# A change to a kernel

A Trainium2 kernel in raw Bass. Each change is traced through the code before it is run; then its result is given, and at the end why.

## The inputs

The reference program's inputs, by name, type and shape:

~~~text
x: float32 [4, 512, 256]
ctx_768: float32 [4, 64, 192]
L0_attn_Wq: float32 [256, 256]
L0_attn_Wk: float32 [256, 256]
L0_attn_Wv: float32 [256, 256]
L0_attn_Wo: float32 [256, 256]
L0_xattn_Wq: float32 [256, 1024]
L0_xattn_Wk: float32 [192, 1024]
L0_xattn_Wv: float32 [192, 1024]
L0_xattn_Wo: float32 [1024, 256]
L0_xattn_bo: float32 [256]
L0_ffn_router_w: float32 [8, 256]
L0_ffn_router_b: float32 [8]
L0_ffn_experts_inter: float32 [7, 256, 1024]
L0_ffn_experts_out: float32 [7, 1024, 256]
L1_attn_Wq: float32 [256, 256]
L1_attn_bq: float32 [256]
L1_attn_Wk: float32 [256, 256]
L1_attn_bk: float32 [256]
L1_attn_Wv: float32 [256, 256]
L1_attn_bv: float32 [256]
L1_attn_Wo: float32 [256, 256]
L1_attn_bo: float32 [256]
L1_xattn_Wq: float32 [256, 256]
L1_xattn_bq: float32 [256]
L1_xattn_Wkv: float32 [512, 192]
L1_xattn_bkv: float32 [512]
L1_xattn_Wo: float32 [256, 256]
L1_xattn_bo: float32 [256]
L1_ffn_wg: float32 [256, 8]
L1_ffn_w1: float32 [8, 256, 1024]
L1_ffn_b1: float32 [8, 1024]
L1_ffn_w2: float32 [8, 1024, 256]
L1_ffn_b2: float32 [8, 256]
L2_attn_W_in: float32 [1024, 256]
L2_attn_conv_w: float32 [512, 1, 4]
L2_attn_conv_b: float32 [512]
L2_attn_W_x: float32 [33, 512]
L2_attn_W_dt: float32 [512, 1]
L2_attn_b_dt: float32 [512]
L2_attn_A_log: float32 [16]
L2_attn_D_param: float32 [512]
L2_attn_W_out: float32 [256, 512]
L2_attn_ln_g: float32 [512]
L2_attn_ln_b: float32 [512]
L2_xattn_g_x: float32 [256]
L2_xattn_b_x: float32 [256]
L2_xattn_g_c: float32 [192]
L2_xattn_b_c: float32 [192]
L2_xattn_Wq: float32 [256, 1024]
L2_xattn_Wk: float32 [192, 1024]
L2_xattn_Wv: float32 [192, 1024]
L2_xattn_Wo: float32 [1024, 256]
L2_ffn_w_gate: float32 [768, 256]
L2_ffn_w_up: float32 [768, 256]
L2_ffn_w_down: float32 [256, 768]
L3_attn_A: float32 [64, 64]
L3_attn_B: float32 [64, 256]
L3_attn_C: float32 [256, 64]
L3_attn_gamma: float32 [256]
L3_attn_beta: float32 [256]
L3_xattn_Wq: float32 [256, 256]
L3_xattn_bq: float32 [256]
L3_xattn_Wk: float32 [192, 256]
L3_xattn_bk: float32 [256]
L3_xattn_Wv: float32 [192, 256]
L3_xattn_bv: float32 [256]
L3_xattn_Wo: float32 [256, 256]
L3_xattn_bo: float32 [256]
L3_ffn_w_gate: float32 [256, 8]
L3_ffn_w_expert: float32 [256, 256]
L3_ffn_b_expert: float32 [256]
~~~

## The kernel

This version passes the check below. Parts that the changes do not touch are left out, as marked.

~~~python
from contextlib import ExitStack
import concourse.bass as bass
from concourse import mybir
F32 = mybir.dt.float32
BF16 = mybir.dt.bfloat16
I32 = mybir.dt.int32
U32 = mybir.dt.uint32
ACT = mybir.ActivationFunctionType
ALU = mybir.AluOpType
AX = mybir.AxisListType.X
P = 128
BATCH, SEQ, DM = 4, 512, 256
TOK = BATCH * SEQ
TILES = TOK // P
QT = SEQ // P
KC = DM // P
HEADS = 16
BANK = 512
NBLK = TOK // BANK
LN_EPS = 1e-5
class Scope:
# ... lines 22 to 28 left out
    def __exit__(self, *a):
# ... lines 30 to 32 left out
        elif self.sems:
# ... lines 34 to 36 left out
    def sb(self, name, shape, dt=F32):
        return self.stack.enter_context(self.nc.sbuf_tensor(f"{self.prefix}_{name}", list(shape), dt))
    def ps(self, name, shape, dt=F32):
        return self.stack.enter_context(self.nc.psum_tensor(f"{self.prefix}_{name}", list(shape), dt))
    def sem(self, name):
        self.sems.append(self.nc.alloc_semaphore(f"{self.prefix}_{name}"))
        return self.sems[-1]
    def block(self):
        return self.nc.Block()
class Chain:
    def __init__(self, eng, sem, base=0):
        self.eng, self.sem, self.base, self.n = eng, sem, base, 0
    def step(self, ins):
        self.n += 1
        ins.then_inc(self.sem, 1)
        self.eng.wait_ge(self.sem, self.base + self.n)
def setup_constants(nc, S, c):
    c["ident"] = S.sb("ident", [P, P])
    c["ones"] = S.sb("ones", [P, P])
    made = S.sem("const_made")
    with S.block() as block:
        @block.gpsimd
        def _(pool):
            nc.gpsimd.memset(c["ident"][:], 0.0).then_inc(made, 1)
            nc.gpsimd.memset(c["ones"][:], 1.0).then_inc(made, 1)
            pool.wait_ge(made, 2)
            nc.gpsimd.affine_select(out=c["ident"][:], in_=c["ident"][:], compare_op=ALU.not_equal, fill=1.0,
                                    base=0, pattern=[[-1, P]], channel_multiplier=1).then_inc(made, 1)
            pool.wait_ge(made, 3)
# ... lines 66 to 74 left out
def issue_loads(nc, block, loads, loaded):
    @block.sync
    def _(sp):
        for dst, src in loads[0::2]:
            sp.dma_start(dst, src).then_inc(loaded[0], 16)
        if loads:
            sp.wait_ge(loaded[0], 16 * len(loads[0::2]))
    def from_act(act):
        for dst, src in loads[1::2]:
            act.dma_start(dst, src).then_inc(loaded[1], 16)
    return from_act
def turn_blocks(nc, pe, groups, pt, ident, loads, loaded, tr_ready, copied):
# ... lines 87 to 91 left out
    for g, group in enumerate(groups):
        if g >= WBANKS:
            n = len(copied)
            pe.wait_ge(copied[g % n], (g - WBANKS) // n + 1)
        for j, (dst, src) in enumerate(group):
            r, n = src.shape[0], src.shape[1]
            ins = nc.tensor.transpose(pt[0:n, g % WBANKS, j, 0:r], src, ident[0:r, 0:r])
        ins.then_inc(tr_ready, 1)
def copy_blocks(eng, copy, groups, pt, tr_ready, copied, first, stride):
    for g in range(first, len(groups), stride):
        eng.wait_ge(tr_ready, g + 1)
        for j, (dst, src) in enumerate(groups[g]):
# ... lines 104 to 109 stand in the diff
    groups = [jobs[j:j + 4] for j in range(0, len(jobs), 4)]
    if "norm" in c:
        normalise(nc, c, *c.pop("norm"), loads, groups)
        return
    with Scope(nc, name) as T:
        pt = T.ps("wt", [P, WBANKS, 4, P])
        loaded, tr_ready = [T.sem("loaded_sp"), T.sem("loaded_act")], T.sem("tr_ready")
        copied = [T.sem("act_copied"), T.sem("dve_copied")]
        with T.block() as block:
            from_act = issue_loads(nc, block, loads, loaded)
            @block.tensor
            def _(pe):
                turn_blocks(nc, pe, groups, pt, c["ident"], loads, loaded, tr_ready, copied)
            @block.scalar
            def _(act):
                from_act(act)
                copy_blocks(act, nc.scalar.copy, groups, pt, tr_ready, copied[0], 0, 2)
                if loads[1::2]:
                    act.wait_ge(loaded[1], 16 * len(loads[1::2]))
            @block.vector
            def _(dve):
                copy_blocks(dve, nc.vector.tensor_copy, groups, pt, tr_ready, copied[1], 1, 2)
def normalise(nc, c, name, affine, loads, groups):
    x, xn, xnT, ident = c["x"], c["xn"], c["xnT"], c["ident"]
    rounds = 1 if affine is None else 2
    with Scope(nc, name) as S:
# ... lines 136 to 141 left out
        var_ready, std_ready, step = S.sem("var_ready"), S.sem("std_ready"), S.sem("step")
# ... lines 143 to 146 left out
        with S.block() as block:
            from_act = issue_loads(nc, block, loads, loaded)
            def copy_turned(eng, copy, half):
                for g in range(half, TILES // 2, 2):
                    eng.wait_ge(tr_ready, g + 1)
                    for kc in range(KC):
                        ins = copy(xnT[:, kc, g * 2 * P:(g + 1) * 2 * P], pt[:, g % 4, 2 * kc:2 * kc + 2, :])
                    ins.then_inc(tr_copied[half], 1)
            @block.vector
            def _(dve):
                ch = Chain(dve, step)
                for r in range(rounds):
                    src = x if r == 0 else xn
# ... lines 160 to 173 left out
                if affine:
# ... lines 175 to 177 left out
                    nc.vector.tensor_tensor(xn[:], xn[:], gb[:, None, 1, :].to_broadcast([P, TILES, DM]), ALU.add).then_inc(xn_ready, TILES)
# ... lines 179 to 200 left out
HD = DM // HEADS
GH = 4
HP = 32
# ... lines 204 to 219 left out
def self_attention(nc, name, c, wts, given, window):
    x, xn, xnT = c["x"], c["xn"], c["xnT"]
# ... lines 222 to 228 left out
    W = SPAN if window else SEQ
# ... lines 230 to 235 left out
    with Scope(nc, name) as S:
# ... lines 237 to 239 left out
        wo = S.sb("wo", [P, KC, DM])
        bqk = S.sb("bqk", [P, 2 * KC]) if given else None
        bvb = S.sb("bvb", [P, DM]) if given else None
        bob = S.sb("bob", [P, DM]) if given else None
        with Scope(nc, name + "w") as R:
            loads, jobs = [], []
# ... lines 246 to 271 left out
        rden = S.sb("rden", [P, 2, QT, GH])
        o_n = S.sb("o_n", [P, 2, QT, DM])
        onT = S.sb("onT", [P, KC, SEQ])
        pT = xn[:].rearrange("p t n -> p (t n)").rearrange("p (u w) -> p u w", w=SEQ)
        s1, s2 = S.ps("s1", [P, 3, BANK]), S.ps("s2", [P, 2, BANK])
        o_ps = S.ps("o_ps", [P, BANK])
        m_ps = S.ps("m_ps", [P, 2, BANK])
        A, B = Bank(S, "bank_a"), Bank(S, "bank_b")
# ... lines 280 to 373 left out
                        ins = nc.tensor.transpose(m_ps[:, 1, q * P:(q + 1) * P], o_raw[:, s % 2, q * P:(q + 1) * P], c["ident"][:])
# ... lines 375 to 380 left out
                            ins = nc.tensor.transpose(m_ps[:, at, q * P:(q + 1) * P], o_n[:, b % 2, q, k * P:(k + 1) * P], c["ident"][:])
# ... lines 382 to 488 left out
                def add(b):
                    for half, (bank, at) in enumerate(((A, 0), (B, 1))):
                        dve.wait_ge(bank.ready, y_at[b, half])
                        tiles = x[:, b * QT + 2 * half:b * QT + 2 * half + 2, :]
                        V.tensor_tensor(tiles, tiles, m_ps[:, at, :].rearrange("p (t n) -> p t n", n=DM), ALU.add).then_inc(bank.free, 1)
                V.tensor_copy(identb[:], c["ident"][:]).then_inc(cleared, 1)
# ... lines 495 to 557 left out
                def copy_out(s):
                    act.wait_ge(pv_done, (s + 1) * QT)
                    if s >= 2:
                        act.wait_ge(B.ready, turn_at[s - 2])
                    E.copy(o_raw[:, s % 2, :], o_ps[:]).then_inc(o_copied, 1)
# ... lines 563 to 685 left out
CTX, CD = 64, 192
CTOK = BATCH * CTX
CT = CTOK // P
CK = ((0, P), (P, CD - P))
HK = HEADS * CTX
def cross_attention(nc, name, c, wts, dh, out_in=False, norm_ctx=False, clamp=None):
    x, xnT, ident, ones = c["x"], c["xnT"], c["ident"], c["ones"]
    inner = HEADS * dh
    NC = inner // P
    HC = P // dh
    bq, bo = wts.get("bq"), wts.get("bo")
    kv_biased = "bk" in wts or "bkv" in wts
    with Scope(nc, name) as S:
# ... lines 699 to 702 left out
        bob = S.sb("bob", [P, DM]) if bo is not None else None
        guarded = clamp is not None
        flag = S.sb("flag", [P, 1], I32) if guarded else None
        with Scope(nc, name + "p") as W:
            wqT = W.sb("wqT", [P, NC, DM])
            wo = W.sb("wo", [P, NC, DM])
            wkv = W.sb("wkv", [P, 2, 2, inner])
            ctxT = W.sb("ctxT", [P, 2, CTOK])
            kvT = W.sb("kvT", [P, 2, NC, CTOK])
            ctx = W.sb("ctx", [P, CT, CD])
            heads = W.sb("heads", [P, HC])
# ... lines 714 to 716 left out
            made = W.sem("made")
# ... lines 718 to 732 left out
                    rawo = R.sb("rawo", [P, KC, DM])
# ... lines 734 to 776 left out
                    step, var_ready, std_ready = R.sem("step"), R.sem("var_ready"), R.sem("std_ready")
# ... lines 778 to 793 left out
                        def _(act):
                            act.wait_ge(var_ready, 1)
                            nc.scalar.activation(tmp[:], tmp[:], ACT.Sqrt).then_inc(std_ready, 1)
# ... lines 797 to 822 left out
            with Scope(nc, name + "g") as R:
# ... lines 824 to 831 left out
                    sums, isnan = R.sb("sums", [P, 2 * BATCH + 1]), R.sb("isnan", [P, 2 * BATCH + 1])
# ... lines 833 to 842 left out
                with R.block() as block:
                    @block.gpsimd
                    def _(pool):
                        for b in range(BATCH):
                            if b >= 2:
                                pool.wait_ge(vo_ready, b - 1)
                            diagonal(nc.gpsimd, b, 1).then_inc(v_diag_ready, 1)
# ... lines 850 to 915 left out
                    def _(act):
                        for b in range(BATCH):
                            act.wait_ge(vo_ready, b + 1)
                            nc.scalar.copy(vo[:, b].rearrange("p j n -> p (j n)"), vo_ps[:].rearrange("p a b n -> p (a b n)")).then_inc(vo_copied, 1)
                            if guarded:
# ... lines 921 to 924 left out
                                nc.scalar.activation(junk[:], qk[:, b].rearrange("p k n -> p (k n)"), ACT.Identity,
                                                     accum_out=sums[:, b:b + 1]).then_inc(summed, 1)
                                act.wait_ge(summed, 2 * b + 1)
                                nc.scalar.activation(junk[0:1, 0:HK], brow[0:1, b, :], ACT.Identity,
                                                     accum_out=sums[0:1, BATCH + b:BATCH + b + 1]).then_inc(summed, 1)
        s_ps = S.ps("s_ps", [P, 2, HK])
        t_ps = S.ps("t_ps", [P, HK])
        y_ps = S.ps("y_ps", [P, BANK])
        x_now = S.sb("x_now", [P, QT, KC, P])
        shifted = S.sb("shifted", [P, 2, HEADS, CTX])
        probs = S.sb("probs", [P, 2, HEADS, CTX])
        probsT = S.sb("probsT", [P, 2, HK])
        negmax = S.sb("negmax", [P, 2, HEADS])
# ... lines 938 to 954 left out
        def run(eng, program, if_nan=False):
# ... lines 956 to 958 left out
            found = eng.value_load(flag[0:1, 0:1], min_val=0, max_val=1)
            with eng.If(found != 0 if if_nan else found == 0):
                program()
        with S.block() as block:
# ... lines 963 to 978 left out
            def _(pe):
                def program():
                    pe.sem_inc(pT_ready, 2)
                    def scores(b, q, t):
# ... lines 983 to 1011 left out
            def _(dve):
                def program():
                    dve.sem_inc(y_added, 1)
                    dve.sem_inc(shifted_ready, 2)
                    SHIFT_STEPS = 1 + (clamp is not None)
                    def shift(b, q, t):
                        ch = Chain(dve, shift_step, t * SHIFT_STEPS)
                        dve.wait_ge(scores_ready, t + 1)
                        src = s_ps[:, q % 2].rearrange("p (h k) -> p h k", k=CTX)
                        if clamp:
                            ch.step(nc.vector.tensor_scalar(clamped[:, q % 2], src, clamp, -clamp, ALU.min, ALU.max))
                            src = clamped[:, q % 2]
# ... lines 1024 to 1026 left out
                        nc.vector.tensor_tensor(shifted[:, q % 2], src, negmax[:, q % 2, :, None].to_broadcast([P, HEADS, CTX]),
                                                ALU.add).then_inc(shifted_ready, 1)
                    def finish(b, q, t):
                        dve.wait_ge(exp_ready, t + 1)
                        Chain(dve, finish_step, t).step(nc.vector.tensor_reduce(rsum[:, q % 2], shifted[:, q % 2], AX, ALU.add))
                        nc.vector.reciprocal(rsum[:, q % 2], rsum[:, q % 2]).then_inc(sum_ready, 1)
                    def body(b, q, t, left):
# ... lines 1034 to 1039 left out
                        dve.wait_ge(y_ready, t + 1)
                        nc.vector.tensor_tensor(x[:, t, :], x[:, t, :], y_ps[:, 0:DM], ALU.add).then_inc(y_added, 1)
# ... lines 1042 to 1047 left out
            def _(act):
                def program():
                    act.sem_inc(pT_copied, 1)
                    def exp(b, q, t):
                        act.wait_ge(shifted_ready, t + 3)
                        nc.scalar.activation(shifted[:, q % 2], shifted[:, q % 2], ACT.Exp).then_inc(exp_ready, 1)
                    def body(b, q, t, left):
                        act.wait_ge(pT_ready, t + 3)
                        nc.scalar.copy(probsT[:, q % 2], t_ps[:]).then_inc(pT_copied, 1)
# ... lines 1057 to 1061 left out
                run(act, program)
        if guarded:
            share = S.sb("share", [P, P])
            share_ready, mean_ready, mean_added, bias_added = (S.sem(n) for n in ("share_ready", "mean_ready", "mean_added", "bias_added"))
            with S.block() as block:
                @block.tensor
                def _(pe):
                    def program():
                        pe.wait_ge(share_ready, 1)
                        for b in range(BATCH):
                            if b:
                                pe.wait_ge(mean_added, b)
                            for j in range(HK // P):
                                ins = nc.tensor.matmul(y_ps[:, 0:DM], share[:], vo[:, b, j, :], start=j == 0, stop=j == HK // P - 1)
                            ins.then_inc(mean_ready, 1)
                    run(pe, program, True)
                @block.vector
                def _(dve):
                    def program():
                        nc.vector.memset(share[:], 1.0 / CTX).then_inc(share_ready, 1)
                        nc.vector.tensor_tensor(x[:], x[:], bob[:, None, :].to_broadcast([P, TILES, DM]), ALU.add).then_inc(bias_added, 1)
                        dve.wait_ge(bias_added, 1)
                        for b in range(BATCH):
# ... lines 1085 to 1090 stand in the diff
def route(nc, S, name, c, gate_w, gate_b, transposed, choices, capacity, dropped_expert=None):
    xnT, ident, ones = c["xnT"], c["ident"], c["ones"]
    T3 = [P, TILES, NE]
    res = {n: [S.sb(f"{n}{j}", [P, TILES]) for j in range(choices)] for n in ("weight", "keep", "slot")}
    with Scope(nc, name) as R:
        wg = R.sb("wg", [P, KC, NE])
        loads, jobs = [], []
        if transposed:
            raw = R.sb("raw", [NE, DM])
            loads.append((raw[:], gate_w))
            jobs = [(wg[:, k, :], raw[:, k * P:(k + 1) * P]) for k in range(KC)]
        else:
            loads.append((wg[:], gate_w.rearrange("(k p) e -> p k e", p=P)))
        bias = None
        if gate_b is not None:
            bias = R.sb("bias", [P, NE])
            loads.append((bias[:], gate_b[None, :].to_broadcast([P, NE])))
        prepare(nc, name + "t", c, loads, jobs)
        lg_ps = R.ps("lg_ps", [P, BANK])
        pos_ps = R.ps("pos_ps", [P, BANK])
        tot_ps = R.ps("tot_ps", [P, BANK])
# ... lines 1112 to 1116 left out
        before = R.sb("before", [P, P])
        lg_ready, shifted_ready, exp_ready, mask_ready, counts_ready, step, made = (R.sem(n) for n in (
# ... lines 1119 to 1123 left out
        with R.block() as block:
            @block.gpsimd
            def _(pool):
                nc.gpsimd.iota(number[:], pattern=[[1, NE]], base=0, channel_multiplier=0,
                               allow_small_or_imprecise_dtypes=True).then_inc(made, 1)
                nc.gpsimd.memset(before[:], 1.0).then_inc(made, 1)
                pool.wait_ge(made, 2)
                nc.gpsimd.affine_select(out=before[:], in_=before[:], compare_op=ALU.is_ge, fill=0.0, base=-1,
                                        pattern=[[1, P]], channel_multiplier=-1).then_inc(made, 1)
            @block.tensor
            def _(pe):
# ... lines 1135 to 1139 left out
                pe.wait_ge(made, 3)
# ... lines 1141 to 1143 left out
                nc.tensor.matmul(tot_ps[:, 0:TILES * NE], ones[:], flat, start=True, stop=True).then_inc(counts_ready, 1)
            @block.scalar
            def _(act):
                act.wait_ge(shifted_ready, 1)
                nc.scalar.activation(probs[:], logits[:], ACT.Exp).then_inc(exp_ready, 1)
            @block.vector
            def _(dve):
# ... lines 1151 to 1159 left out
                v.tensor_tensor(logits[:], logits[:], per_tile(small), ALU.subtract).then_inc(shifted_ready, 1)
                dve.wait_ge(exp_ready, 1)
# ... lines 1162 to 1188 left out
                src, dst = sums_a, sums_b
                for d in (1, 2, 4, 8):
                    ch.step(v.tensor_copy(dst[:, 0:d, :], src[:, 0:d, :]))
                    ch.step(v.tensor_tensor(dst[:, d:, :], src[:, d:, :], src[:, 0:TILES - d, :], ALU.add))
                    src, dst = dst, src
# ... lines 1194 to 1219 left out
def gated_linear(nc, name, c, wts, capacity):
    x, xnT = c["x"], c["xnT"]
    with Scope(nc, name) as S:
# ... lines 1223 to 1228 left out
        y_ready, y_read, step = S.sem("y_ready"), S.sem("y_read"), S.sem("step")
# ... lines 1230 to 1250 left out
def mixture(nc, name, c, wts, n_exp, choices, disp, eout, filled):
    x, xn, ident, ones = c["x"], c["xn"], c["ident"], c["ones"]
    cap = TOK // NE
    CTL = cap // P
    HID = 1024
    HC = HID // P
# ... lines 1257 to 1261 left out
        S.noop = S.sb("noop", [P, TILES]) if l0 else None
# ... lines 1263 to 1290 left out
        t_ps = S.ps("t_ps", [P, KC, cap])
# ... lines 1292 to 1442 left out
def quantised_ffn(nc, name, c, wts):
    x, xn, xnT, ident, ones = c["x"], c["xn"], c["xnT"], c["ident"], c["ones"]
    FF = 768
    FC = FF // P
# ... lines 1447 to 1459 left out
            step = R.sem("step")
# ... lines 1461 to 1493 left out
         y_ready, y_added) = (S.sem(n) for n in ("step", "peak_ready", "row_ps_ready", "row_ready", "all_ready", "x_quantised", "ff_ready",
                                                 "ff_copied", "rounded", "sig_ready", "o_ready", "y_ready", "y_added"))
# ... lines 1496 to 1613 left out
def state_space(nc, name, c, wts):
    x, xn, xnT, ident = c["x"], c["xn"], c["xnT"], c["ident"]
    NS = 64
    ROUNDS = 9
    with Scope(nc, name) as S:
# ... lines 1619 to 1626 left out
                def _(dve):
                    nc.vector.memset(bT[:], 0.0)
                    nc.vector.memset(pw[:], 0.0)
# ... lines 1630 to 1636 left out
        X = S.sb("X", [P, 2, SEQ])
# ... lines 1638 to 1640 left out
        u_ready, added, p_ready, p_copied, y_ready, y_free = (S.sem(n) for n in ("u_ready", "added", "p_ready", "p_copied", "y_ready", "y_free"))
# ... lines 1642 to 1686 left out
        base = S.sb("base", [P, TILES, DM])
        low = S.sb("low", [P, TILES, DM])
        finite = S.sb("finite", [P, TILES, DM], I32)
        step, var_ready, std_ready = S.sem("step"), S.sem("var_ready"), S.sem("std_ready")
# ... lines 1691 to 1713 left out
            def _(act):
                act.wait_ge(var_ready, 1)
                nc.scalar.activation(tmp[:], tmp[:], ACT.Sqrt).then_inc(std_ready, 1)
def selective_scan(nc, name, c, wts):
    x, xn, xnT, ident, ones = c["x"], c["xn"], c["xnT"], c["ident"], c["ones"]
# ... lines 1719 to 1721 left out
    with Scope(nc, name) as S:
# ... lines 1723 to 1727 left out
        A = S.sb("A", [P, NST])
        sel = S.sb("sel", [P, 2 * NST, P], BF16)
        hmax = S.sb("hmax", [P, BATCH * NST * 2 + 1])
        flag_f, flag = S.sb("flag_f", [P, 2]), S.sb("flag", [P, 1], I32)
        with Scope(nc, name + "w") as R:
            raw_in, raw_out, raw_x = R.sb("raw_in", [P, 8, DM]), R.sb("raw_out", [P, KC, DI]), R.sb("raw_x", [NX, DI])
            made, a_ready = R.sem("made"), R.sem("a_ready")
# ... lines 1735 to 1748 left out
                def _(pool):
                    ch = Chain(pool, made)
                    ch.step(nc.gpsimd.memset(sel[:], 0.0))
                    for n in range(3):
                        ch.step(nc.gpsimd.affine_select(out=sel[:], in_=sel[:], compare_op=ALU.not_equal, fill=1.0, base=-2 * NST * n,
                                                        pattern=[[-1, 2 * NST], [0, P]], channel_multiplier=1))
                @block.vector
                def _(dve):
                    nc.vector.memset(hmax[:], 0.0)
                    nc.vector.tensor_scalar(A[:], A[:], 5.0, None, ALU.min).then_inc(a_ready, 1)
                    dve.wait_ge(a_ready, 2)
                    nc.vector.tensor_scalar(A[:], A[:], -1.0, None, ALU.mult)
                @block.scalar
                def _(act):
                    act.wait_ge(a_ready, 1)
                    nc.scalar.activation(A[:], A[:], ACT.Exp).then_inc(a_ready, 1)
# ... lines 1765 to 1775 left out
            def _(dve):
                nc.vector.memset(T["xd3"][:], 0.0)
# ... lines 1778 to 1780 left out
            step, summed, bad = F.sem("step"), F.sem("summed"), F.sem("bad")
# ... lines 1782 to 1793 left out
                def _(pe):
                    pe.wait_ge(bad, 1)
                    nc.tensor.matmul(b_ps[:, 0, 0:1], ones[:], flag_f[:, 1:2], start=True, stop=True).then_inc(summed, 1)
# ... lines 1797 to 1800 left out
            def _(dve):
                nc.vector.tensor_tensor(x[:], x[:], xn[:], ALU.add)
def scan_pass(F, name, nc, c, T, ps, w, hmax, gate_dram, dims, flag):
    def run(eng, program):
        if flag is None:
            program()
            return
        with eng.If(eng.value_load(flag[0:1, 0:1], min_val=0, max_val=1) != 0):
            program()
    for part, block in (("i", scan_inputs), ("r", scan_states if flag is not None else scan_fast), ("o", scan_outputs if flag is not None else scan_close)):
# ... lines 1811 to 1813 left out
    xnT = c["xnT"]
# ... lines 1815 to 1853 left out
                nc.tensor.matmul(b_ps[:, 0, :], c["ones"][NX - 1:NX, :], xd[NX - 1:NX, :], start=True, stop=True).then_inc(dt_ps_ready, 1)
# ... lines 1855 to 1867 left out
            def program():
                pe.sem_inc(pre_ready, 1)
                batches(pe, first, both, last)
# ... lines 1871 to 1929 left out
            def program():
                step = Chain(dve, split_done)
                step.step(V.memset(xc, 0.0))
                batches(dve, first, both, last)
# ... lines 1934 to 1961 left out
            def program():
                act.sem_inc(z_stored, 16)
                batches(act, first, both, softplus_tail)
            run(act, program)
        @block.sync
        def _(sp):
            def program():
                with sp.Fori(0, BATCH) as b:
                    sp.wait_ge(z_done, b * C4 + C4)
                    sp.dma_start(gate_dram[bass.ds(b, 1)].rearrange("b p c t -> p (b c) t"), gate).then_inc(z_stored, 16)
                sp.wait_ge(z_stored, 16 * BATCH + 16)
            run(sp, program)
def scan_states(G, nc, c, T, ps, w, hmax, gate_dram, dims, exact, run):
    ident = c["ident"]
# ... lines 1976 to 2083 left out
    ident, xn = c["ident"], c["xn"]
    winT, wxT, woutT, cols, conv_w, A, sel = w
    acc, b_ps, t_ps = ps
# ... lines 2087 to 2182 left out
        def _(pool):
            for i in range(N):
                pool.wait_ge(w_ready, i + 1)
                nc.gpsimd.tensor_scalar(wd[:, i % 3], wd[:, i % 3], 10.0, -10.0, ALU.min, ALU.max).then_inc(clipped, 1)
                pool.wait_ge(dA_made, i + 1)
                nc.gpsimd.memset(dA[:, i % 2, :, 0:1], 0.0).then_inc(dA_ready, 1)
# ... lines 2189 to 2196 left out
            def weigh(i, tb):
                b, n, r = i // NST, i % NST, turn_use(i, tb)
                act.wait_ge(t_ready, r + 1)
                if i:
                    act.wait_ge(acc_done, QT * (i - 1) + tb + 1)
                E.activation(hCT[:, tb, :], t_ps[:, r % 2, :], ACT.Copy, scale=ct[:, b % 2, tb, n:n + 1]).then_inc(hC_ready, 1)
# ... lines 2203 to 2207 left out
            def copy_out(b):
                act.wait_ge(acc_done, QT * NST * (b + 1))
                act.wait_ge(dtu_ready, b + 1)
                E.copy(dt_all[:, b], acc[:]).then_inc(y_copied, 1)
# ... lines 2212 to 2230 left out
    xn, ident = c["xn"], c["ident"]
    winT, wxT, woutT, cols, conv_w, A, sel = w
    yT, d_ps, _ = ps
# ... lines 2234 to 2239 left out
    step, var_ready, std_ready, stats_ready, skip_ready, normed, yT_ready, mixed, gated, delta_ready, delta_copied, gate_even = (G.sem(n) for n in (
        "step", "var_ready", "std_ready", "stats_ready", "skip_ready", "normed", "yT_ready", "mixed", "gated", "delta_ready", "delta_copied", "gate_even"))
# ... lines 2242 to 2305 left out
            def copy_out(b):
                for half in range(2):
                    act.wait_ge(delta_ready, 2 * b + half + 1)
                    t = b * QT + 2 * half
                    E.copy(xn[:, t:t + 2, :], d_ps[:, half, :].rearrange("p (t n) -> p t n", n=DM)).then_inc(delta_copied, 1)
# ... lines 2311 to 2323 left out
        def _(sp):
            for b in range(BATCH):
                if b >= 2:
                    sp.wait_ge(gated, b - 1)
                sp.dma_start(gate[:, b % 2], gate_dram[b]).then_inc((gate_even, gate_odd)[b % 2], 16)
def scan_outputs(G, nc, c, T, ps, w, hmax, gate_dram, dims, exact, run):
    xn, ones = c["xn"], c["ones"]
# ... lines 2331 to 2349 left out
    with G.block() as block:
# ... lines 2351 to 2380 left out
            def program():
                pe.sem_inc(centred, 1)
                batches(pe, first, both, project)
# ... lines 2384 to 2419 left out
            def program():
                dve.sem_inc(v_ready, 1)
                dve.sem_inc(delta_ready, 1)
                batches(dve, first, both, finish)
            run(dve, program)
        @block.scalar
        def _(act):
            E = nc.scalar
# ... lines 2428 to 2436 left out
            def copy_out(b):
                for q in range(QT):
                    act.wait_ge(delta_ready, b * QT + (q + 2))
                    E.copy(xn[:, b * QT + q, :], big[:, q, 0:DM]).then_inc(delta_copied, 1)
# ... lines 2441 to 2447 left out
            def program():
                act.sem_inc(delta_copied, 4)
                batches(act, first, both, copy_out)
            run(act, program)
        @block.sync
        def _(sp):
            def program():
                sp.dma_start(gate[:, 0], gate_dram[0]).then_inc(gate_in, 16)
                with sp.Fori(1, BATCH) as b:
                    sp.wait_ge(yf_ready, b)
                    sp.dma_start(gate[:, 0], gate_dram[bass.ds(b, 1)].rearrange("b p c t -> p (b c) t")).then_inc(gate_in, 16)
            run(sp, program)
EXP_M20 = 2.0611536224385579e-09
EXP_70 = 2.2e30
def zero_fill_slots(nc, S, c):
# ... lines 2463 to 2469 left out
    with S.block() as block:
        @block.vector
        def _(dve):
            nc.vector.memset(zeros[:], 0.0).then_inc(zeroed, 1)
        @block.scalar
        def _(act):
            act.wait_ge(zeroed, 1)
            for n in range(2):
                disp, _, filled = c[f"moe{n}"]
                act.dma_start(disp.rearrange("(t p) d -> p t d", p=P),
                              zeros[:, None, :].to_broadcast([P, disp.shape[0] // P, DM])).then_inc(filled, 16)
def decoder_kernel(nc, w, out, first=0, last=12):
    c = {}
    def of(prefix):
        return {n[len(prefix):]: ap for n, ap in w.items() if n.startswith(prefix)}
    def stage(n):
        return first <= n < last
    with Scope(nc, "g") as S:
        c["x"] = S.sb("x", [P, TILES, DM])
        c["xn"] = S.sb("xn", [P, TILES, DM])
        c["xnT"] = S.sb("xnT", [P, KC, TOK])
# ... lines 2491 to 2494 left out
        c["ctx_dram"] = w["ctx_768"].rearrange("b k c -> (b k) c").rearrange("(t p) c -> p t c", p=P)
# ... lines 2496 to 2498 left out
            def _(sp):
                for q in range(4):
                    sp.dma_start(c["x"][:, 4 * q:4 * q + 4, :], x_dram[:, 4 * q:4 * q + 4, :]).then_inc(x_loaded, 16)
                sp.wait_ge(x_loaded, 64)
        if stage(0):
            c["norm"] = ("l0a", None)
            self_attention(nc, "l0at", c, of("L0_attn_"), given=False, window=True)
        if stage(1):
            c["norm"] = ("l0b", None)
            cross_attention(nc, "l0x", c, of("L0_xattn_"), dh=64)
        if stage(2):
            c["norm"] = ("l0c", None)
            mixture(nc, "l0f", c, of("L0_ffn_"), 7, 2, *c["moe0"])
        if stage(3):
            c["norm"] = ("l1a", None)
# ... lines 2514 to 2520 stand in the diff
        if stage(6):
            c["norm"] = ("l2a", None)
            selective_scan(nc, "l2s", c, of("L2_attn_"))
        if stage(7):
            l2x = of("L2_xattn_")
            c["norm"] = ("l2b", (l2x["g_x"], l2x["b_x"]))
            cross_attention(nc, "l2x", c, l2x, dh=64, norm_ctx=True)
        if stage(8):
            c["norm"] = ("l2c", None)
            quantised_ffn(nc, "l2f", c, of("L2_ffn_"))
        if stage(9):
            c["norm"] = ("l3a", None)
# ... lines 2533 to 2539 stand in the diff
        with S.block() as block:
            @block.sync
            def _(sp):
                for q in range(4):
                    sp.dma_start(out_dram[:, 4 * q:4 * q + 4, :], c["x"][:, 4 * q:4 * q + 4, :]).then_inc(x_stored, 16)
                sp.wait_ge(x_stored, 64)
                for n in range(2):
                    sp.wait_ge(c[f"moe{n}"][2], 16)
_OUTS = [((4, 512, 256), "float32")]
def kernel(**inputs):
    import numpy as _np
# ... lines 2551 to 2555 left out
    for name, value in inputs.items():
        a = _np.ascontiguousarray(value)
        arrays[f"in_{name}_dram"] = a
        args[name] = nc.dram_tensor(f"in_{name}_dram", a.shape, _mybir.dt.from_np(a.dtype), kind="ExternalInput").ap()
    shape, dtype = _OUTS[0]
    out = nc.dram_tensor("out_0_dram", shape, _mybir.dt.from_np(_np.dtype(dtype)), kind="ExternalOutput").ap()
# ... lines 2562 to 2564 left out
~~~

## The check

Each version is built for the chip and then run in the instruction-level simulator with its race detector on. The run must end, and the outputs must be finite and agree with the reference within bounds. A version can fail by a data race, a semaphore race, a deadlock, NaN or inf, wrong values, a read of memory that it has not written, or a refusal by the build. The simulator fills memory that was never written with NaN and refuses most reads of bytes that still belong to an earlier tile.

## Change 1, to the kernel above

~~~diff
--- before.py
+++ after.py
@@ -104,6 +104,8 @@
             ps = pt[0:src.shape[1], g % WBANKS, j, 0:src.shape[0]]
             if len(dst.shape) == 3:
                 ps = ps.rearrange("p (a b) -> p a b", b=dst.shape[2])
+            elif len(dst.shape) == 4:
+                ps = ps.rearrange("p (a b c) -> p a b c", b=dst.shape[2], c=dst.shape[3])
             ins = copy(dst, ps)
         ins.then_inc(copied, 1)
 def prepare(nc, name, c, loads, jobs):
@@ -1085,6 +1087,316 @@
                             dve.wait_ge(mean_ready, b + 1)
                             tiles_b = x[:, b * QT:(b + 1) * QT, :]
                             nc.vector.tensor_tensor(tiles_b, tiles_b, y_ps[:, None, 0:DM].to_broadcast([P, QT, DM]), ALU.add).then_inc(mean_added, 1)
+                    run(dve, program, True)
+def narrow_cross_attention(nc, name, c, wts, out_in=False, clamp=None):
+    x, xnT, ident, ones = c["x"], c["xnT"], c["ident"], c["ones"]
+    D = DM // HEADS
+    HC = P // D
+    NT = TILES
+    V1 = D + 1
+    guarded = clamp is not None
+    bk_row = wts["bkv"].rearrange("(h n w) -> n h w", n=2, w=D)[0:1] if out_in else wts["bk"].rearrange("(o h w) -> o h w", o=1, w=D)
+    bv_row = wts["bkv"].rearrange("(h n w) -> n h w", n=2, w=D)[1:2] if out_in else wts["bv"].rearrange("(o h w) -> o h w", o=1, w=D)
+    with Scope(nc, name) as S:
+        wq, wo = S.sb("wq", [P, KC, DM]), S.sb("wo", [P, KC, DM])
+        wkv = S.sb("wkv", [P, 2, 2, DM])
+        bq, bk = S.sb("bq", [P, KC]), S.sb("bk", [1, HEADS, D])
+        bv, bob = S.sb("bv", [P, HEADS, D]), S.sb("bob", [P, DM])
+        ctxT = S.sb("ctxT", [P, 2, CTOK])
+        flag = S.sb("flag", [P, 1], I32) if guarded else None
+        with Scope(nc, name + "r") as R:
+            ctx = R.sb("ctx", [P, CT, CD])
+            loads, jobs = [(ctx[:], c["ctx_dram"])], []
+            if out_in:
+                rawkv, rawq, rawo = R.sb("rawkv", [P, 4, CD]), R.sb("rawq", [P, KC, DM]), R.sb("rawo", [P, KC, DM])
+                loads += [(rawkv[:], wts["Wkv"].rearrange("(i p) c -> p i c", p=P)), (rawq[:], wts["Wq"].rearrange("(c p) d -> p c d", p=P)),
+                          (rawo[:], wts["Wo"].rearrange("(c p) d -> p c d", p=P))]
+                for i in range(4):
+                    for k, (k0, kn) in enumerate(CK):
+                        jobs.append((wkv[0:kn, k, :, i * 4 * D:(i + 1) * 4 * D].rearrange("p n (h w) -> p h n w", w=D), rawkv[:, i, k0:k0 + kn]))
+                for dst, src in ((wq, rawq), (wo, rawo)):
+                    for k in range(KC):
+                        for o in range(KC):
+                            jobs.append((dst[:, k, o * P:(o + 1) * P], src[:, o, k * P:(k + 1) * P]))
+            else:
+                loads += [(wq[:], wts["Wq"].rearrange("(k p) n -> p k n", p=P)), (wo[:], wts["Wo"].rearrange("(k p) n -> p k n", p=P))]
+                for n, w in enumerate(("Wk", "Wv")):
+                    for k, (k0, kn) in enumerate(CK):
+                        loads.append((wkv[0:kn, k, n, :], wts[w][k0:k0 + kn, :]))
+            loads += [(bq[:], wts["bq"].rearrange("(c p) -> p c", p=P)), (bk[:], bk_row), (bv[:], bv_row.to_broadcast([P, HEADS, D])),
+                      (bob[:], wts["bo"][None, :].to_broadcast([P, DM]))]
+            jobs += [(ctxT[0:kn, k, i * P:(i + 1) * P], ctx[:, i, k0:k0 + kn]) for i in range(CT) for k, (k0, kn) in enumerate(CK)]
+            with nc.allow_non_contiguous_dma(reason="bias vectors by feature"):
+                prepare(nc, name + "t", c, loads, jobs)
+        heads = S.sb("heads", [P, HC])
+        ctxd = S.sb("ctxd", [P, 2, BATCH, 2, CTX])
+        kT = S.sb("kT", [P, KC, CTOK])
+        kd = S.sb("kd", [P, BATCH, KC, HC, CTX])
+        vd = S.sb("vd", [P, BATCH, HEADS, V1])
+        qT = S.sb("qT", [P, KC, TOK])
+        s_ps, t_ps = S.ps("s_ps", [P, 2, HK]), S.ps("t_ps", [P, HK])
+        o_ps, m_ps = S.ps("o_ps", [P, BANK]), S.ps("m_ps", [P, BANK])
+        with Scope(nc, name + "k") as R:
+            (made, k_ready, k_copied, dup_made, v_ready, v_kept, q_ready, q_kept, bo_added, diag_made, cleared, nan_step, nan_found, nan_ready) = (R.sem(n) for n in (
+                "made", "k_ready", "k_copied", "dup_made", "v_ready", "v_kept", "q_ready", "q_kept", "bo_added", "diag_made", "cleared", "nan_step", "nan_found", "nan_ready"))
+            sums, isnan, anynan = (R.sb(n, [P, BATCH * KC + 1]) for n in ("sums", "isnan", "anynan")) if guarded else (None, None, None)
+            ones_row = R.sb("ones_row", [1, CTOK])
+            q_bank = s_ps[:].rearrange("p a (b n) -> p (a b) n", n=BANK)
+            with R.block() as block:
+                @block.gpsimd
+                def _(pool):
+                    G = nc.gpsimd
+                    ch = Chain(pool, made)
+                    ch.step(G.memset(ones_row[:], 1.0))
+                    ch.step(G.memset(heads[:], 1.0))
+                    ch.step(G.affine_select(out=heads[:], in_=heads[:], compare_op=ALU.is_ge, fill=0.0, base=0, pattern=[[-D, HC]], channel_multiplier=1))
+                    ch.step(G.affine_select(out=heads[:], in_=heads[:], compare_op=ALU.is_ge, fill=0.0, base=D - 1, pattern=[[D, HC]], channel_multiplier=-1))
+                    G.tensor_tensor(x[:], x[:], bob[:, None, :].to_broadcast([P, TILES, DM]), ALU.add).then_inc(bo_added, 1)
+                @block.tensor
+                def _(pe):
+                    for o, ps in enumerate((m_ps, o_ps)):
+                        for k, (k0, kn) in enumerate(CK):
+                            nc.tensor.matmul(ps[:, 0:CTOK], wkv[0:kn, k, 0, o * P:(o + 1) * P], ctxT[0:kn, k, :], start=k == 0, stop=False)
+                        if o == 0:
+                            pe.wait_ge(made, 1)
+                        nc.tensor.matmul(ps[:, 0:CTOK], bk[0:1, o * HC:(o + 1) * HC, :].rearrange("o h w -> o (h w)"), ones_row[0:1, :],
+                                         start=False, stop=True).then_inc(k_ready, 1)
+                    for b in range(BATCH):
+                        if b == 1:
+                            pe.wait_ge(dup_made, 2)
+                            for v in range(BATCH):
+                                for k, (k0, kn) in enumerate(CK):
+                                    ins = nc.tensor.matmul(t_ps[:, v * DM:(v + 1) * DM], ctxd[0:kn, k, v].rearrange("p r k -> p (r k)"), wkv[0:kn, k, 1, :],
+                                                           start=k == 0, stop=k == 1)
+                                ins.then_inc(v_ready, 1)
+                        for o in range(KC):
+                            j = b * KC + o
+                            if j >= 4:
+                                pe.wait_ge(q_kept, j - 3)
+                            for k in range(KC):
+                                ins = nc.tensor.matmul(q_bank[:, j % 4, :], wq[:, k, o * P:(o + 1) * P], xnT[:, k, b * SEQ:(b + 1) * SEQ],
+                                                       start=k == 0, stop=k == KC - 1)
+                            ins.then_inc(q_ready, 1)
+                    if guarded:
+                        pe.wait_ge(nan_found, 1)
+                        pe.wait_ge(k_copied, KC)
+                        nc.tensor.matmul(m_ps[:, 0:1], ones[:], anynan[:, 0:1], start=True, stop=True).then_inc(nan_ready, 1)
+                @block.scalar
+                def _(act):
+                    for j in range(BATCH * KC):
+                        b, o = j // KC, j % KC
+                        act.wait_ge(q_ready, j + 1)
+                        if guarded:
+                            if j == 0:
+                                act.wait_ge(cleared, 1)
+                            nc.scalar.activation(qT[:, o, b * SEQ:(b + 1) * SEQ], q_bank[:, j % 4, :], ACT.Identity, bias=bq[:, o:o + 1],
+                                                 accum_out=sums[:, j:j + 1]).then_inc(q_kept, 1)
+                        else:
+                            nc.scalar.activation(qT[:, o, b * SEQ:(b + 1) * SEQ], q_bank[:, j % 4, :], ACT.Identity, bias=bq[:, o:o + 1]).then_inc(q_kept, 1)
+                @block.vector
+                def _(dve):
+                    V = nc.vector
+                    if guarded:
+                        V.memset(sums[:], 0.0).then_inc(cleared, 1)
+                    for k, (k0, kn) in enumerate(CK):
+                        V.tensor_copy(ctxd[0:kn, k], ctxT[0:kn, k].rearrange("p (b k) -> p b k", k=CTX)[:, :, None, :].to_broadcast([kn, BATCH, 2, CTX])).then_inc(dup_made, 1)
+                    V.memset(vd[:], 0.0).then_inc(diag_made, 1)
+                    for o, ps in enumerate((m_ps, o_ps)):
+                        dve.wait_ge(k_ready, o + 1)
+                        V.tensor_scalar(kT[:, o, :], ps[:, 0:CTOK], D ** -0.5, None, ALU.mult).then_inc(k_copied, 1)
+                    dve.wait_ge(made, 4)
+                    dve.wait_ge(k_copied, KC)
+                    for b in range(BATCH):
+                        for o in range(KC):
+                            V.tensor_tensor(kd[:, b, o], kT[:, o, None, b * CTX:(b + 1) * CTX].to_broadcast([P, HC, CTX]),
+                                            heads[:, :, None].to_broadcast([P, HC, CTX]), ALU.mult)
+                    dve.wait_ge(diag_made, 1)
+                    for r in range(2):
+                        at = slice(r * CTX, (r + 1) * CTX)
+                        V.memset(vd[at, :, r::2, D:V1], 1.0)
+                        for b in range(BATCH):
+                            dve.wait_ge(v_ready, b // 2 * 2 + 2)
+                            V.tensor_tensor(vd[at, b, r::2, 0:D], t_ps[at, b * DM:(b + 1) * DM].rearrange("p (h w) -> p h w", w=D)[:, r::2, :],
+                                            bv[at, r::2, :], ALU.add).then_inc(v_kept, 1)
+                    if guarded:
+                        ch = Chain(dve, nan_step)
+                        dve.wait_ge(cleared, 1)
+                        ch.step(V.tensor_reduce(sums[:, BATCH * KC:], kT[:].rearrange("p k n -> p (k n)"), AX, ALU.add))
+                        dve.wait_ge(q_kept, BATCH * KC)
+                        ch.step(V.tensor_tensor(isnan[:], sums[:], sums[:], ALU.not_equal))
+                        V.tensor_reduce(anynan[:, 0:1], isnan[:], AX, ALU.max).then_inc(nan_found, 1)
+                        dve.wait_ge(nan_ready, 1)
+                        V.tensor_scalar(flag[:], m_ps[:, 0:1], 0.5, None, ALU.is_gt)
+        shifted = S.sb("shifted", [P, 3, HEADS, CTX])
+        pT = S.sb("pT", [P, 2, HK])
+        negmax, rden = S.sb("negmax", [P, 2, HEADS]), S.sb("rden", [P, 2, HEADS])
+        o_n, oT = S.sb("o_n", [P, 2, HEADS, D]), S.sb("oT", [P, 2, KC, P])
+        (scores_ready, shift_step, shifted_ready, exp_ready, turned, pT_copied, o_ready, div_step, on_ready, oT_ready, oT_copied, y_ready, y_added) = (S.sem(n) for n in (
+            "scores_ready", "shift_step", "shifted_ready", "exp_ready", "turned", "pT_copied", "o_ready", "div_step", "on_ready", "oT_ready", "oT_copied", "y_ready", "y_added"))
+        def run(eng, program, if_nan=False):
+            if not guarded:
+                program()
+                return
+            found = eng.value_load(flag[0:1, 0:1], min_val=0, max_val=1)
+            with eng.If(found != 0 if if_nan else found == 0):
+                program()
+        with S.block() as block:
+            @block.tensor
+            def _(pe):
+                def scores(t):
+                    if t >= 2:
+                        pe.wait_ge(shifted_ready, t - 1)
+                    for k in range(KC):
+                        ins = nc.tensor.matmul(s_ps[:, t % 2, k * BANK:(k + 1) * BANK], qT[:, k, t * P:(t + 1) * P],
+                                               kd[:, t // QT, k].rearrange("p h k -> p (h k)"), start=True, stop=True)
+                    ins.then_inc(scores_ready, 1)
+                def turn(t):
+                    pe.wait_ge(exp_ready, t + 1)
+                    if t:
+                        pe.wait_ge(pT_copied, t)
+                    for j in range(HK // P):
+                        ins = nc.tensor.transpose(t_ps[:, j * P:(j + 1) * P], shifted[:, t % 3, 2 * j:2 * j + 2, :].rearrange("p h k -> p (h k)"), ident[:])
+                    ins.then_inc(turned, 1)
+                def weigh(t):
+                    pe.wait_ge(pT_copied, t + 1)
+                    if t:
+                        pe.wait_ge(on_ready, t)
+                    for j in range(HK // P):
+                        ins = nc.tensor.matmul(o_ps[:, j * 2 * V1:(j + 1) * 2 * V1], pT[:, t % 2, j * P:(j + 1) * P],
+                                               vd[:, t // QT, 2 * j:2 * j + 2, :].rearrange("p h w -> p (h w)"), start=True, stop=True)
+                    ins.then_inc(o_ready, 1)
+                def turn_out(t):
+                    pe.wait_ge(on_ready, t + 1)
+                    if t:
+                        pe.wait_ge(y_added, t)
+                    for k in range(KC):
+                        ins = nc.tensor.transpose(m_ps[:, k * P:(k + 1) * P], o_n[:, t % 2, k * HC:(k + 1) * HC, :].rearrange("p h w -> p (h w)"), ident[:])
+                    ins.then_inc(oT_ready, 1)
+                def outputs(t):
+                    pe.wait_ge(oT_copied, t + 1)
+                    for k in range(KC):
+                        ins = nc.tensor.matmul(m_ps[:, DM:2 * DM], oT[:, t % 2, k, :], wo[:, k, :], start=k == 0, stop=k == KC - 1)
+                    ins.then_inc(y_ready, 1)
+                def program():
+                    scores(0)
+                    scores(1)
+                    turn(0)
+                    for t in range(NT):
+                        if t + 2 < NT:
+                            scores(t + 2)
+                        if t:
+                            turn_out(t - 1)
+                        if t + 1 < NT:
+                            turn(t + 1)
+                        weigh(t)
+                        if t:
+                            outputs(t - 1)
+                    turn_out(NT - 1)
+                    outputs(NT - 1)
+                run(pe, program)
+            @block.vector
+            def _(dve):
+                V = nc.vector
+                def shift(t):
+                    ch = Chain(dve, shift_step, t * (3 if clamp else 1))
+                    dve.wait_ge(scores_ready, t + 1)
+                    src = s_ps[:, t % 2].rearrange("p (h k) -> p h k", k=CTX)
+                    top = negmax[:, t % 2]
+                    low = top[:, :, None].to_broadcast([P, HEADS, CTX])
+                    ch.step(V.tensor_reduce(top, src, AX, ALU.max, negate=True))
+                    if t >= 3:
+                        dve.wait_ge(turned, t - 2)
+                    if clamp:
+                        ch.step(V.tensor_scalar(top, top, clamp, -clamp, ALU.min, ALU.max))
+                        ch.step(V.scalar_tensor_tensor(out=shifted[:, t % 3], in0=src, scalar=-clamp, in1=low, op0=ALU.max, op1=ALU.add))
+                        V.tensor_scalar(shifted[:, t % 3], shifted[:, t % 3], 0.0, None, ALU.min).then_inc(shifted_ready, 1)
+                    else:
+                        V.tensor_tensor(shifted[:, t % 3], src, low, ALU.add).then_inc(shifted_ready, 1)
+                def divide(t):
+                    dve.wait_ge(o_ready, t + 1)
+                    src = o_ps[:, 0:HEADS * V1].rearrange("p (h w) -> p h w", w=V1)
+                    Chain(dve, div_step, t).step(V.reciprocal(rden[:, t % 2], src[:, :, D]))
+                    if t >= 2:
+                        dve.wait_ge(oT_ready, t - 1)
+                    V.tensor_tensor(o_n[:, t % 2], src[:, :, 0:D], rden[:, t % 2, :, None].to_broadcast([P, HEADS, D]), ALU.mult).then_inc(on_ready, 1)
+                def add(t):
+                    dve.wait_ge(y_ready, t + 1)
+                    V.tensor_tensor(x[:, t, :], x[:, t, :], m_ps[:, DM:2 * DM], ALU.add).then_inc(y_added, 1)
+                def program():
+                    shift(0)
+                    shift(1)
+                    for t in range(NT):
+                        if t + 2 < NT:
+                            shift(t + 2)
+                        divide(t)
+                        if t:
+                            add(t - 1)
+                    add(NT - 1)
+                run(dve, program)
+            @block.scalar
+            def _(act):
+                E = nc.scalar
+                def exp(t):
+                    act.wait_ge(shifted_ready, t + 1)
+                    E.activation(shifted[:, t % 3], shifted[:, t % 3], ACT.Exp).then_inc(exp_ready, 1)
+                def copy_turned(t):
+                    act.wait_ge(turned, t + 1)
+                    if t >= 2:
+                        act.wait_ge(o_ready, t - 1)
+                    E.copy(pT[:, t % 2, :], t_ps[:]).then_inc(pT_copied, 1)
+                def copy_out(t):
+                    act.wait_ge(oT_ready, t + 1)
+                    if t >= 2:
+                        act.wait_ge(y_ready, t - 1)
+                    E.copy(oT[:, t % 2].rearrange("p k t -> p (k t)"), m_ps[:, 0:DM]).then_inc(oT_copied, 1)
+                def program():
+                    exp(0)
+                    exp(1)
+                    copy_turned(0)
+                    for t in range(NT):
+                        if t:
+                            copy_out(t - 1)
+                        if t + 1 < NT:
+                            copy_turned(t + 1)
+                        if t + 2 < NT:
+                            exp(t + 2)
+                    copy_out(NT - 1)
+                run(act, program)
+        if guarded:
+            share, vm = S.sb("share", [P, P]), S.sb("vm", [P, BATCH, HEADS, D])
+            share_ready, mean_ready, mean_copied, out_ready, out_added = (S.sem(n) for n in (
+                "share_ready", "mean_ready", "mean_copied", "out_ready", "out_added"))
+            with S.block() as block:
+                @block.tensor
+                def _(pe):
+                    def program():
+                        pe.wait_ge(share_ready, 2)
+                        for b in range(BATCH):
+                            if b:
+                                pe.wait_ge(out_added, b)
+                            for k in range(KC):
+                                ins = nc.tensor.matmul(m_ps[:, k * P:(k + 1) * P], vm[:, b, k * HC:(k + 1) * HC, :].rearrange("p h w -> p (h w)"), share[:],
+                                                       start=True, stop=True)
+                            ins.then_inc(mean_ready, 1)
+                            pe.wait_ge(mean_copied, b + 1)
+                            for k in range(KC):
+                                ins = nc.tensor.matmul(m_ps[:, DM:2 * DM], oT[:, 0, k, :], wo[:, k, :], start=k == 0, stop=k == KC - 1)
+                            ins.then_inc(out_ready, 1)
+                    run(pe, program, True)
+                @block.vector
+                def _(dve):
+                    def program():
+                        V = nc.vector
+                        V.memset(share[:], 1.0 / CTX).then_inc(share_ready, 1)
+                        V.tensor_copy(vm[:], vd[:, :, :, 0:D]).then_inc(share_ready, 1)
+                        for b in range(BATCH):
+                            dve.wait_ge(mean_ready, b + 1)
+                            if b:
+                                dve.wait_ge(out_ready, b)
+                            V.tensor_copy(oT[:, 0].rearrange("p k t -> p (k t)"), m_ps[:, 0:DM]).then_inc(mean_copied, 1)
+                            dve.wait_ge(out_ready, b + 1)
+                            tiles_b = x[:, b * QT:(b + 1) * QT, :]
+                            V.tensor_tensor(tiles_b, tiles_b, m_ps[:, None, DM:2 * DM].to_broadcast([P, QT, DM]), ALU.add).then_inc(out_added, 1)
                     run(dve, program, True)
 NE = 8
 BIG = 1 << 20
@@ -2514,7 +2826,7 @@
             self_attention(nc, "l1at", c, of("L1_attn_"), given=True, window=False)
         if stage(4):
             c["norm"] = ("l1b", None)
-            cross_attention(nc, "l1x", c, of("L1_xattn_"), dh=16, out_in=True)
+            narrow_cross_attention(nc, "l1x", c, of("L1_xattn_"), out_in=True)
         if stage(5):
             c["norm"] = ("l1c", None)
             mixture(nc, "l1f", c, of("L1_ffn_"), 8, 1, *c["moe1"])
@@ -2533,7 +2845,7 @@
             state_space(nc, "l3s", c, of("L3_attn_"))
         if stage(10):
             c["norm"] = ("l3b", None)
-            cross_attention(nc, "l3x", c, of("L3_xattn_"), dh=16, clamp=1e4)
+            narrow_cross_attention(nc, "l3x", c, of("L3_xattn_"), clamp=1e4)
         if stage(11):
             c["norm"] = ("l3c", None)
             gated_linear(nc, "l3f", c, of("L3_ffn_"), 100)
~~~

### Trace

1. Hunks.
- `copy_blocks`: adds a 4-D view of the `pt` PSUM slice for a 4-D `dst`.
- New `narrow_cross_attention`: a load scope (`wq`, `wo`, `wkv`, `bq`, `bk`, `bv`, `bob`, `ctxT`); block "k" (`heads`, `ctxd`, `kT`, `kd`, `vd`, `qT`; PSUM `s_ps`, `t_ps`, `o_ps`, `m_ps`; 14 semaphores); a 16-tile main block (13 semaphores); a guarded fallback block (`share`, `vm`).
- Stage 4 calls it with `out_in=True`, no clamp.
- Stage 10 calls it with `clamp=1e4`, so guarded.

2. 4-D copy. D=16, HC=8. `dst` is `[kn, 4, 2, 16]` in "p h n w" order, 128 elements. The `ps` slice is `[kn, 128]`, viewed as a=4, b=2, c=16. Rows of `rawkv[:, i]` are read as (h, n, w), the order `bk_row` uses for `bkv`. Head 4i+h lands at columns 64i+16h. The real `Wkv` layout is in left-out lines.

3. PSUM. `s_ps` is 2×1024 fp32, 4 banks; `t_ps` 2; `o_ps` 1; `m_ps` 1. The total is 8, allocated after `prepare` has closed its scope. The allocations of the outer scope "g" are partly left out. New SBUF per partition in KiB: `qT` 16, `kd` 16, `shifted` 12, `pT` 8, `ctxd` 4, `vd` 4.25, `vm` 4, weights about 12, beside `x`, `xn`, `xnT` at 48. That is far below 208.

4. Block "k", keys. The o=0 group writes `m_ps[:, 0:256]`: k=0 with start, k=1 on 64 rows, then a 1-row bias matmul after `pe.wait_ge(made, 1)` for `ones_row`. The o=1 group writes `o_ps`. Can row-tiled writes collide in one bank? The Trainium skill, page "TensorE: Matmul & The Clock Gate", takes the row tile from the operands' start partition; all start at 0, so no two different row tiles are involved. VectorE reads each bank after `k_ready` ≥ o+1, raised by the last matmul; that page states matmuls complete in program order. `kd` reads `kT` after `k_copied` ≥ 2 and `heads` after `made` ≥ 4.

5. Values. The matmuls wait `dup_made` ≥ 2. v=0,1 write bank 0 of `t_ps`, v=2,3 bank 1, each group closed before the next start. `dve.wait_ge(v_ready, b // 2 * 2 + 2)` gives 2, 2, 4, 4, so a bank is read only after both of its groups. The Trainium skill, page "PSUM — Partial Sum Buffer", says a start clears bits and not data, so v=0's sums survive v=1. `V.memset(vd[:], 0.0)` raises `diag_made` to 1, waited before the partial writes. The ones column (16) and the value columns (0:16) are disjoint. For r=1 `bv[at]`, `t_ps[at]` and `vd[at]` all start at partition 64, with one PSUM input.

6. Queries. j=0..7 use bank j%4. j=4 waits `q_kept` ≥ 1, the read of j=0; j=7 waits 4, the read of j=3. ScalarE waits `q_ready` ≥ j+1. GpSimd's `x += bob` is SBUF only, and no other instruction in this block touches `x`.

7. Guard. `sums` is `[P, 9]`. The memset raises `cleared`; ScalarE at j=0 and VectorE both wait on it. Columns 0..7 come from `accum_out`, column 8 from the reduce; `isnan` follows `q_kept` ≥ 8. The flag matmul waits `nan_found` and `k_copied` ≥ 2, which frees `m_ps`. Only `anynan[:, 0:1]` is read, and it is written.

8. Block boundaries. `kd`, `flag`, the ones column and `x` cross to the next block with no semaphore; `bo_added` and `v_kept` are never waited on. The lines that clear a scope's semaphores are left out, and a block is `nc.Block()`, whose end no printed line shows. Printed code shows `nc.vector.memset(hmax[:], 0.0)` and `flag` crossing blocks unsignalled, which supports a barrier at block end without proving it.

9. Scores and shift. `scores(2)` rewrites `s_ps[:, 0]` after `shifted_ready` ≥ 1, the end of `shift(0)`. `scores(15)` waits 14, the end of `shift(13)`, same slot. `shift(t)` rewrites `shifted[:, t % 3]` after `turned` ≥ t−2, the end of `turn(t-3)`, which followed `exp(t-3)`. Chain bases: three steps with clamp, base 3t; one without, base t. Is `negmax[:, t % 2]` rewritten under its reader? With clamp the reader is itself a chain step. Without clamp, `shift(t-2)`'s final add is covered by `scores_ready` ≥ t+1, since `scores(t)` waited for it.

10. Turn and weigh. `turn(t)` rewrites `t_ps` after `pT_copied` ≥ t. `copy_turned(t)` rewrites `pT[:, t % 2]` after `o_ready` ≥ t−1, which is `weigh(t-2)`. `weigh(t)` rewrites `o_ps` after `on_ready` ≥ t; its columns end at 8×34 = 272 ≤ 512. Transposed chunk j has head 2j keys on partitions 0–63 and head 2j+1 on 64–127, matching the nonzero halves of `vd`. `rden[:, t % 2]` reuse is covered because `weigh(t)` waited on `divide(t-1)`, through a chain that includes `divide(t-2)`: `on_ready` ≥ t counts both. `o_n[:, t % 2]` waits `oT_ready` ≥ t−1.

11. The shared bank `m_ps`. Can two engines meet there? `turn_out(t)` writes 0:256 after `y_added` ≥ t, so after `add(t-1)`. `copy_out(t)` reads after `oT_ready` ≥ t+1. `outputs(t)` writes 256:512 after `oT_copied` ≥ t+1. `add(t)` reads after `y_ready` ≥ t+1. `turn_out(t+1)` follows `add(t)`. The four accesses form one strict chain.

12. Deadlock. Trip 0: TensorE `scores(2)` needs `shift(0)`; `turn(1)` needs `exp(1)` and `copy_turned(0)`, both in ScalarE's prologue; `weigh(0)` then runs. Trip 1: `scores(3)` needs `shift(1)`; `turn_out(0)` needs `divide(0)`, behind `shift(2)`, which needs only `scores(2)`. `turn(2)` needs `exp(2)` and `copy_turned(1)` from ScalarE trip 0. VectorE `shift(3)` needs `scores(3)` and `turn(0)`. `outputs(0)` needs `copy_out(0)`, first in ScalarE trip 1. Trip 2: `turn_out(1)` needs `add(0)`, in VectorE trip 1 after `divide(1)`, which needs `weigh(1)`, already issued. `turn(3)` needs `exp(3)`, behind `copy_out(0)` and `copy_turned(2)`, both free. Tail: `turn_out(15)` needs `divide(15)` and `add(14)`; `outputs(14)` precedes it. No cycle appears.

13. Arithmetic. Scores are (xn·Wq+bq)·(k+bk)×0.25, with `kd` masking each head's 16 rows. Clamp: `top` = −clamp(max). The expression max(s, −c) − clamp(max), then min with 0, equals clamp(s) − clamp(max): for s > c both give 0. The denominator includes exp(0) = 1 for each head, and the normalised weights sum to 1, so `bv` enters once. `bob` is added once per token.

14. Fallback. It runs only with `flag` set. `vmᵀ·share` averages 64 keys, the other half being zero. `mean_copied`, `out_ready` and `out_added` chain the `m_ps` accesses. Its five semaphores stay at zero when skipped.

15. Forecast. No printed line yields a certain fault. The riskiest new access is the single bank `m_ps`, used by three engines, closed by `pe.wait_ge(y_added, t)` and `pe.wait_ge(oT_copied, t + 1)`. The remaining risk lies in what is unseen: block-end ordering, the builder's acceptance of the 4-D and broadcast operands, and the weight layouts. A pass is expected.

Verdict before the run: it passes the check (chance of passing: 66 in 100).

### Result

The version passed the check. It also gave the right result on a Trainium2 chip.

## Why change 1 passed

A near version failed with a data race:

~~~text
PsumBankConflict: PSUM bank conflict (core 0): DVE READ(l1x_m_ps) and the earlier PE WRITE(l1x_m_ps) both use PSUM bank 7, partitions 0-31, and nothing orders them: the earlier instruction is PE instruction #3260 and engine DVE is only synchronized with PE instructions through #3259.
Prior Instruction I-10013 :  PE Matmult out=[dt.float32@l1x_m_ps_set+256:[[512, 128], [1, 256]]] in=[dt.float32@l1x_ctxT_set:[[512, 128], [1, 256]], dt.float32@l1x_wkv_set+128:[[1024, 128], [1, 128]]] start_tensor_calc=True stop_tensor_calc=False tile_size=(128, 128) tile_position=(0, 0) 
[cut]
~~~

From that version to this one (the hunks that bear on the fault; 5 others are left out):

~~~diff
--- before.py
+++ after.py
@@ -1155,10 +1155,10 @@
                 @block.tensor
                 def _(pe):
-                    for o in range(KC):
+                    for o, ps in enumerate((m_ps, o_ps)):
                         for k, (k0, kn) in enumerate(CK):
-                            nc.tensor.matmul(m_ps[:, o * CTOK:(o + 1) * CTOK], wkv[0:kn, k, 0, o * P:(o + 1) * P], ctxT[0:kn, k, :], start=k == 0, stop=False)
+                            nc.tensor.matmul(ps[:, 0:CTOK], wkv[0:kn, k, 0, o * P:(o + 1) * P], ctxT[0:kn, k, :], start=k == 0, stop=False)
                         if o == 0:
                             pe.wait_ge(made, 1)
-                        nc.tensor.matmul(m_ps[:, o * CTOK:(o + 1) * CTOK], bk[0:1, o * HC:(o + 1) * HC, :].rearrange("o h w -> o (h w)"), ones_row[0:1, :],
+                        nc.tensor.matmul(ps[:, 0:CTOK], bk[0:1, o * HC:(o + 1) * HC, :].rearrange("o h w -> o (h w)"), ones_row[0:1, :],
                                          start=False, stop=True).then_inc(k_ready, 1)
                     for b in range(BATCH):
@@ -1202,7 +1202,7 @@
                         V.tensor_copy(ctxd[0:kn, k], ctxT[0:kn, k].rearrange("p (b k) -> p b k", k=CTX)[:, :, None, :].to_broadcast([kn, BATCH, 2, CTX])).then_inc(dup_made, 1)
                     V.memset(vd[:], 0.0).then_inc(diag_made, 1)
-                    for o in range(KC):
+                    for o, ps in enumerate((m_ps, o_ps)):
                         dve.wait_ge(k_ready, o + 1)
-                        V.tensor_scalar(kT[:, o, :], m_ps[:, o * CTOK:(o + 1) * CTOK], D ** -0.5, None, ALU.mult).then_inc(k_copied, 1)
+                        V.tensor_scalar(kT[:, o, :], ps[:, 0:CTOK], D ** -0.5, None, ALU.mult).then_inc(k_copied, 1)
                     dve.wait_ge(made, 4)
                     dve.wait_ge(k_copied, KC)
~~~

The most fragile place is the key projection, where TensorE and VectorE overlap in time. The Trainium skill, page "PSUM — Partial Sum Buffer", gives the rule: two engines may not use one bank and quadrant at once, even on disjoint columns. The message applies the same rule.

The near version put both key groups into `m_ps[:, o * CTOK:(o + 1) * CTOK]`, columns 0:256 and 256:512 of one 512-column bank. `dve.wait_ge(k_ready, o + 1)` at o=0 covers only the first group. The message names I-10013, a start matmul with `m_ps_set+256` and `wkv_set+128`: the first matmul of o=1. VectorE was synchronized through #3259, likely the o=0 bias matmul that raises `k_ready`. The read is cut from the message; it is likely the `tensor_scalar` into `kT[:, 0, :]`.

This version has `for o, ps in enumerate((m_ps, o_ps))` on both engines. The same wait stands, but o=1 now writes `o_ps`, a different bank, so the wait covers every write to the bank being read. The next write to `m_ps` in that block, the guarded flag matmul, follows `pe.wait_ge(k_copied, KC)`.

By the skill page, the near version would risk a collision error and wrong reads on a chip (not run).

The trace in hindsight. Step 4 decided it: o=0 in `m_ps`, o=1 in `o_ps`, each read after `k_ready` ≥ o+1. It never asked why two tensors were needed, and step 15 ranked the main loop's use of `m_ps` as riskiest, whereas the near version failed at the key groups. The eight banks of step 3 recount as 4+2+1+1, consistent with bank 7 in the message. Steps 2 and 3 rested on left-out lines, the `Wkv` layout and outer allocations, and step 8 on block-end ordering, which no printed line shows. The pass and the chip result settle these for the tested inputs, along with the builder's acceptance of the 4-D and broadcast operands. Whether the fallback of step 14 executed is not shown.

To carry over. When several matmul groups feed a VectorE or ScalarE read that waits group by group, map each group to its 2 KiB PSUM bank and check that the wait covers every TensorE write that can still be in flight in the bank being read, not only the columns read.
